# Transformer block: Toeplitz mixing, LoRA routing, quantised attention, mixture of experts

A Trainium2 kernel in raw Bass, and a series of changes to it. Each change is traced through the code, then its result is given.

The kernel holds eight 128-row blocks of `X` in SBUF and takes each through a Toeplitz mixing stage, a routed low-rank stage, attention with rounded inputs, and a two-group mixture of experts. SP issues most loads, the transposing DMAs of the expert inputs and the stores; PE multiplies and transposes into the eight banks of `PS`; ScalarE, VectorE and GpSimd share the elementwise work. The attention loop over `s` overlaps several rows, so most buffers have two slots chosen by `b % 2`, and the expert loop alternates `PS` banks 2, 3 with 4, 5 over 18 units. Every engine has its own instruction stream, and only counted semaphores such as `a_sub`, `a_sa`, `a_ex`, `e_h` and `e_ht` order one stream against another.

## The inputs

The reference program's inputs, by name, type and shape:

~~~text
x: float32 [8, 128, 256]
ctx_2048: float32 [8, 128, 256]
g_xattn: float32 [2]
g_ffn: float32 [2]
L0_xattn_ssm_kernel: float32 [16, 256]
L0_xattn_D: float32 [16]
L0_ffn_base_W: float32 [256, 256]
L0_ffn_router_W: float32 [32, 256]
L0_ffn_A: float32 [64, 256]
L0_ffn_B: float32 [256, 64]
L0_ffn_biases: float32 [64]
L1_xattn_wq: float32 [256, 256]
L1_xattn_bq: float32 [256]
L1_xattn_wkv: float32 [512, 256]
L1_xattn_bkv: float32 [512]
L1_xattn_wp: float32 [256, 256]
L1_xattn_bp: float32 [256]
L1_ffn_gate: float32 [8, 256]
L1_ffn_expert_bias: float32 [8]
L1_ffn_w1: float32 [8, 128, 256]
L1_ffn_w2: float32 [8, 256, 128]
L1_ffn_w3: float32 [8, 128, 256]
L1_ffn_shared_w1: float32 [128, 256]
L1_ffn_shared_w2: float32 [256, 128]
L1_ffn_shared_w3: float32 [128, 256]
~~~

## The kernel

This version passes the check below. Parts that the changes do not touch are left out, as marked.

~~~python
from contextlib import ExitStack
import concourse.bass as bass
from concourse import mybir
F32 = mybir.dt.float32
BF16 = mybir.dt.bfloat16
F16 = mybir.dt.float16
ALU = mybir.AluOpType
ACT = mybir.ActivationFunctionType
AX = mybir.AxisListType
P = 128
VW = 32
NB = 8
DM = 256
NH0, HD0 = 16, 8
NL = DM // P
NH1, HD1 = 16, 16
NR, RP, TOPK = 64, 2, 8
NE, HID = 8, 128
GT = 4
NG = NB // GT
EPS = 1e-5
QMAX = 127.0
SMIN = 1e-8
LORA = TOPK * 16.0 / TOPK
ROUND = 1.5 * 2.0 ** 23
HALF0 = 1536.0
ROUND_H = ROUND + 0x6600
GONE = -3.0e38
FULL = 3.0e38
NS = 14
RING = 6
XS = 8
BOTH = (3, 4, 5)
ROWS_AT = {1: (4, 5), 2: (6,), 3: (7,), 6: (8,), 7: (9,), 8: (10,), 9: (11, 12), 10: (13,), 11: (14,), 12: (15,)}
D_AT, BIAS_AT = 0, NH0
BV_AT = BIAS_AT + NR
BP_AT = BV_AT + DM
EB_AT = BP_AT + DM
G_AT = EB_AT + NE
ROWS = G_AT + 4
class Steps:
    def __init__(self, eng, sem):
        self.eng, self.sem, self.n = eng, sem, 0
    def mark(self, ins):
        ins.then_inc(self.sem, 1)
        self.n += 1
    def wait(self):
        self.eng.wait_ge(self.sem, self.n)
def build(nc, x, ctxr, kern, consts, rows, cols, wff, bt, wkv, wqp, gate, w1, w3, w2, sw1, sw3, sw2, out):
    with ExitStack() as ctx:
        def sb(name, shape, dt=F32):
            return ctx.enter_context(nc.sbuf_tensor(name, shape, dt))
        def sem(name):
            return ctx.enter_context(nc.semaphore(name))
        PS = ctx.enter_context(nc.psum_tensor("PS", [P, 8, 512], F32))
        X = sb("X", [P, NB, DM])
        CT = sb("CT", [P, NL, NB, P])
        T_R = sb("T_R", [P, NH0 * 2 * P])
# ... lines 59 to 61 left out
        WST = sb("WST", [P, 2, 2048])
        QT = sb("QT", [P, NL, NB, P])
        CON = sb("CON", [P, 2 * P + 2])
        ROW = sb("ROW", [P, ROWS])
        COL = sb("COL", [P, 4])
        WFF = sb("WFF", [P, NL, 352])
        BT = sb("BT", [NR, DM])
        WKV = sb("WKV", [P, NL, 2 * DM])
        WQP = sb("WQP", [P, 4, DM])
        IDB = sb("IDB", [P, P], BF16)
        IDH = sb("IDH", [P, P], F16)
        KP = sb("KP", [NH0, 384])
        lagged = nc.dram_tensor("lagged", [NH0, 384], F32).ap()
        TG = sb("TG", [P, 4])
        NMR = sb("NMR", [P, NB])
        MV = sb("MV", [P, NB, 2])
        ST6 = sb("ST6", [P, NB, 6])
        RS = sb("RS", [P, NB])
        LNV = sb("LNV", [P, NB])
        EPSC = sb("EPSC", [P, 1])
        HALFM = sb("HALFM", [P, 1])
        WS = sb("WS", [P, 4])
        WR = sb("WR", [P, 4])
        SWPB = sb("SWPB", [P, DM])
        BPG = sb("BPG", [P, DM])
        ONES = sb("ONES", [P, P])
        SM = sb("SM", [P, 512])
        I = CON[:, 0:P]
        T = T_R[:, :].rearrange("p (h c) -> p h c", h=NH0)
        J = CON[:, P:2 * P]
        KV = R1[:, 0:RING * 1024].rearrange("p (s c n) -> p s c n", s=RING, c=NL * NB)
        PR = R2[:, :].rearrange("p (c i h j) -> p c i h j", c=NL * NB, i=8, h=NH0)
        MASK = CON[:, 2 * P:2 * P + 2]
        def carve(region, at=0):
            at = [at]
            def take(n, dt=F32):
# ... lines 98 to 104 left out
        FZ = t(2 * DM).rearrange("p (a d) -> p a d", a=2)
        FZT = t(2 * DM).rearrange("p (a k n) -> p a k n", a=2, k=NL)
        FE = t(2 * 32).rearrange("p (a n) -> p a n", a=2)
        FE1 = t(2 * 32).rearrange("p (a n) -> p a n", a=2)
        FS = t(2 * 32).rearrange("p (a n) -> p a n", a=2)
        FL = t(2 * NR).rearrange("p (a n) -> p a n", a=2)
        FR = t(2 * NR).rearrange("p (a n) -> p a n", a=2)
        FSP = t(2 * NR).rearrange("p (a n) -> p a n", a=2)
        FM8 = t(2 * 8).rearrange("p (a n) -> p a n", a=2)
        FSUM = t(2)
        FRS = t(2)
        FMG = t(2 * NR).rearrange("p (a n) -> p a n", a=2)
        FMT = t(2 * P).rearrange("p (a n) -> p a n", a=2)
        t = carve(R1)
        KT = t(NB * 2 * P).rearrange("p (c b m) -> p c b m", b=NB, c=2)
        V = t(NB * NH1 * VW).rearrange("p (b h d) -> p b h d", b=NB, h=NH1)
# ... lines 121 to 126 left out
        GW = t(NL * NE).rearrange("p (k n) -> p k n", k=NL)
        HST = t(512)
        XPB = t(NB * DM).rearrange("p (b d) -> p b d", b=NB)
        Z0 = XPB
        t = carve(R3)
        WQI = t(4 * DM, BF16).rearrange("p (w k n) -> p w k n", w=2, k=NL)
        WQT = t(4 * DM).rearrange("p (a n) -> p a n", a=4)
        WQB = t(4 * DM, BF16).rearrange("p (a n) -> p a n", a=4)
        DG = t(2 * P).rearrange("p (a n) -> p a n", a=2)
        t = carve(R2)
        AZ = t(2 * DM).rearrange("p (a d) -> p a d", a=2)
        AT_ = t(2 * DM).rearrange("p (a d) -> p a d", a=2)
        ATH = AT_[:, :, :].rearrange("p a d -> p (a d)").bitcast(F16).rearrange("p (a d w) -> p a d w", a=2, w=2)
        AQT = t(2 * DM, BF16).rearrange("p (a k n) -> p a k n", a=2, k=NL)
        AQH = t(2 * DM).rearrange("p (a c n) -> p a c n", a=2, c=2)
        O = t(2 * DM).rearrange("p (a d) -> p a d", a=2)
        OT_ = t(2 * DM).rearrange("p (a d) -> p a d", a=2)
        OTH = OT_[:, :, :].rearrange("p a d -> p (a d)").bitcast(F16).rearrange("p (a d w) -> p a d w", a=2, w=2)
        OQT = t(2 * DM, BF16).rearrange("p (a k n) -> p a k n", a=2, k=NL)
        KBD = t(2 * 4 * P).rearrange("p (a c s m) -> p a c s m", a=2, c=2, s=2)
        SS = t(2 * 16 * P).rearrange("p (a k m) -> p a k m", a=2, k=16)
        ET = t(2 * 16 * P).rearrange("p (a k n) -> p a k n", a=2, k=16)
# ... lines 149 to 151 left out
        Y = t(2 * DM).rearrange("p (a d) -> p a d", a=2)
        OTS = t(2 * 512).rearrange("p (a n) -> p a n", a=2)
        t = carve(R2)
        MX = QT[:, :, :, :].rearrange("p a b n -> p (a b n)").rearrange("p (b d) -> p b d", b=NB)
        s_at = carve(SS[:, :, :, :].rearrange("p a k m -> p (a k m)"))
        XB = s_at(XS * GT * DM, BF16).rearrange("p (a b d) -> p a b d", a=XS, b=GT)
        s_at = carve(ET[:, :, :, :].rearrange("p a k n -> p (a k n)"))
        XBT = s_at(XS * NL * 512, BF16).rearrange("p (a j k n) -> p a j k n", a=XS, j=GT, k=NL)
        t2 = carve(CT[:, :, :, :].rearrange("p a b n -> p (a b n)"))
        MZT = t2(NG * NL * 512).rearrange("p (g k n) -> p g k n", g=NG, k=NL)
        HS = t(2 * 512).rearrange("p (a n) -> p a n", a=2)
        HT = t(2 * 512, BF16).rearrange("p (a n) -> p a n", a=2)
        AM, AS, AR = SM[:, 0:8], SM[:, 8:16], SM[:, 16:24]
        OM, OS, OR = SM[:, 24:32], SM[:, 32:40], SM[:, 40:48]
        MX1 = SM[:, 48:48 + 32].rearrange("p (a k) -> p a k", a=2)
        RO = SM[:, 80:80 + 32].rearrange("p (a k) -> p a k", a=2)
        take = carve(SM, 112)
        GE, GE1, GS, GM = (take(GT * NE).rearrange("p (b n) -> p b n", b=GT) for _ in range(4))
        GR, GL = (take(GT * NS).rearrange("p (b n) -> p b n", b=GT) for _ in range(2))
        GG = take(NB * NE).rearrange("p (b n) -> p b n", b=NB)
        L = {n: sem("ld_" + n) for n in ("x0", "x1", "kern", "lag", "g", "ctx", "ctx1", "k0", "k1", "k2", "k3", "con", "row", "col", "wff", "bt", "wkv",
# ... lines 173 to 251 left out
        o_sc = sem("o_sc")
        a_zp = sem("a_zp")
        o_qp = sem("o_qp")
        y_d, x3_d = sem("y_d"), sem("x3_d")
        m_ln, m_rs, m_z, m_tr, m_zt, m_gl, m_ge, m_gt = (sem(n) for n in (
            "m_ln",
            "m_rs",
# ... lines 259 to 271 left out
        e_xa, e_xd = sem("e_xa"), sem("e_xd")
        e_td = [sem("e_td%d" % n) for n in range(XS)]
        x4, stored = sem("x4"), sem("stored")
        last_si, last_ht, last_acc = sem("last_si"), sem("last_ht"), sem("last_acc")
        PREP = 9
        NPR = 5
        PAIRS = 44
        FOLD0 = 2
        FOLD_H = 10
        FOLD1 = 4
        WARM = 26
        FRT = 8
        AZT = 4
        ONT = 5
        LATE = 3
        MGT = 2 * GT + 4
        block = ctx.enter_context(nc.Block())
        AB = NL * NB
        CTH = CT[:, :, :, :].rearrange("p a b n -> p (a b) n")
        QTH = QT[:, :, :, :].rearrange("p a b n -> p (a b) n")
        def q_bank(b):
            return PS[:, 4 + b // 2, DM * (b % 2):DM * (b % 2) + DM]
        def upper(eng, h, lo=0, hi=AB):
            k = CTH[:, lo:hi, HD0 * h:HD0 * h + HD0]
            return eng.tensor_tensor(KV[:, h % RING, lo:hi, 0:32].rearrange("p c (i j) -> p c i j", i=4),
                                     k[:, :, 0:4].unsqueeze(3).to_broadcast([P, hi - lo, 4, 8]),
                                     k.unsqueeze(2).to_broadcast([P, hi - lo, 4, 8]), ALU.mult)
        def middle(eng, h, lo=0, hi=AB):
            k = CTH[:, lo:hi, HD0 * h + 4:HD0 * h + 8]
            return eng.tensor_tensor(KV[:, h % RING, lo:hi, 32:40].rearrange("p c (i j) -> p c i j", i=2),
                                     k[:, :, 0:2].unsqueeze(3).to_broadcast([P, hi - lo, 2, 4]),
                                     k.unsqueeze(2).to_broadcast([P, hi - lo, 2, 4]), ALU.mult)
        def lower(eng, h, lo=0, hi=AB):
            k = CTH[:, lo:hi, HD0 * h + 6:HD0 * h + 8]
            return eng.tensor_tensor(KV[:, h % RING, lo:hi, 40:44].rearrange("p c (i j) -> p c i j", i=2),
                                     k.unsqueeze(3).to_broadcast([P, hi - lo, 2, 2]),
                                     k.unsqueeze(2).to_broadcast([P, hi - lo, 2, 2]), ALU.mult)
        def f_bank(b):
            return 5 if b == NB - 1 else 2 + b % 2
        def route_bank(b):
            return 5 if b == NB - 1 else 6 + b % 2
        def v_bank(b):
            return 5 if b < NB - 2 else 4
        def a_bank(b):
            return 4 if b < 2 else 6
        def o_bank(b):
            return 6 if b < NB - LATE else (b - NB + LATE) % 2
        def acc(g, j):
            return PS[:, ((0, 1), (6, 0))[g][j // 2], DM * (j % 2):DM * (j % 2) + DM]
        GE_AT = 4
        LOG = 512 - GT * NE
        TC = [0, 2, 4, 10, NH0]
        PLAIN = 2
        UNITS = NG * (NE + 1)
        HALF = DM
        def gates_done(g):
            return MGT * (g + 1) - g
        def roots(b):
            return b if b < GT else b - 1
        def expert(v):
            return v - v // (NE + 1) - 1
        def unit(u):
            return u + 1 + u // NE
        @block.sync
        def _(sp):
            def lags(n, src):
                lo, hi = TC[n], TC[n + 1]
                sp.dma_start(T[:, lo:hi, :], bass.AP(src.tensor, lo * 384, [[1, P], [384, hi - lo], [1, 2 * P]])
                             ).then_inc(L["k%d" % n], 16)
            def rows_in(n):
                sp.dma_start(X[:, GT * n:GT * n + GT, :], x[:, GT * n:GT * n + GT, :]).then_inc(L["x%d" % n], 16)
            rows_in(0)
            rows_in(1)
            sp.dma_start(CT[:, 0, :, :], ctxr[:, 0, :, :]).then_inc(L["ctx"], 16)
            lags(0, kern)
            sp.dma_start(CT[:, 1, :, :], ctxr[:, 1, :, :]).then_inc(L["ctx1"], 16)
            sp.wait_ge(L["lag"], 16)
            lags(1, lagged)
            lags(2, lagged)
            lags(3, lagged)
            sp.dma_start(WKV[:, :, :], wkv).then_inc(L["wkv"], 16)
            sp.dma_start(WFF[:, :, :], wff).then_inc(L["wff"], 16)
            sp.dma_start(BT[:, :], bt).then_inc(L["bt"], 16)
            sp.dma_start(WST[:, 0, :].rearrange("p (k e n) -> p k e n", k=NL, e=NE), w1).then_inc(L["w1"], 16)
            sp.dma_start(WST[:, 1, :].rearrange("p (k e n) -> p k e n", k=NL, e=NE), w3).then_inc(L["w3"], 16)
            sp.wait_ge(wcast, 1)
            sp.dma_start(WST[:, 0, :].rearrange("p (e n) -> p e n", e=NE), w2).then_inc(L["w2"], 16)
            for name, dst, src in (("gate", GW, gate), ("sw1", SW1, sw1), ("sw3", SW3, sw3)):
                sp.dma_start(dst, src).then_inc(L[name], 16)
            sp.dma_start(SW2, sw2).then_inc(L["sw2"], 16)
            def store(b):
                sp.wait_ge(x4, b + 1)
                sp.dma_start(out[b], X[:, b, :]).then_inc(stored, 16)
            for u in range(NG * NE):
                if u == 0:
                    sp.wait_ge(a_pv, NB)
                sp.wait_ge(e_xb, 2 * (u + 1))
                late = sum(n <= u for n in BOTH)
                sp.wait_ge(e_xa, u + 1 + late)
                sp.wait_ge(e_xd, u + 1 - late)
                if u >= XS:
                    sp.wait_ge(e_h, 2 * (unit(u - XS) + 1))
                sp.dma_start(XBT[:, u % XS].rearrange("p j k n -> p (j k) n"),
                             XB[:, u % XS].rearrange("p j d -> p (j d)"), transpose=True).then_inc(e_td[u % XS], 16)
            for b in range(NB):
                store(b)
            sp.wait_ge(stored, 16 * NB)
        @block.gpsimd
        def _(pool):
            nc.gpsimd.memset(ONES[:, :], 1.0).then_inc(ones_s, 1)
            nc.gpsimd.memset(HALFM[:, :], -0.5).then_inc(ones_s, 1)
            nc.gpsimd.memset(EPSC[:, :], EPS).then_inc(ones_s, 1)
            nc.gpsimd.memset(GL[:, :, :], FULL).then_inc(ones_s, 1)
            pool.wait_ge(L["kern"], 16)
            nc.gpsimd.tensor_tensor(KP[:, P - 1:P], KP[:, P - 1:P], KP[:, 383:384], ALU.add).then_inc(lag0, 1)
            pool.wait_ge(L["ctx"], 16)
            upper(nc.gpsimd, 1, 0, NB).then_inc(kv_p, 1)
            middle(nc.gpsimd, 1, 0, NB).then_inc(kv_p, 1)
            lower(nc.gpsimd, 1, 0, NB).then_inc(kv_p, 1)
            pool.wait_ge(L["ctx1"], 16)
            upper(nc.gpsimd, 1, NB, AB).then_inc(kv_p, 1)
            middle(nc.gpsimd, 1, NB, AB).then_inc(kv_p, 1)
            lower(nc.gpsimd, 1, NB, AB).then_inc(kv_p, 1)
            for h in range(2, NH0):
                if h >= RING:
                    pool.wait_ge(conv, h - RING + 1)
                if h == 3:
                    pool.wait_ge(nmr, 2)
                upper(nc.gpsimd, h).then_inc(kv_p, 1)
                middle(nc.gpsimd, h).then_inc(kv_p, 1)
                lower(nc.gpsimd, h).then_inc(kv_p, 1)
            def bias_values(b):
                pool.wait_ge(vev, min(b, NB - 2) + 1)
# ... lines 405 to 419 left out
            def bias_rows(b):
                pool.wait_ge(x2, b + 1)
                nc.gpsimd.tensor_tensor(XPB[:, b, :], X[:, b, :], BPG[:, :], ALU.add).then_inc(xpb, 1)
            def rows(b):
                pool.wait_ge(a_rs, 2 * (b + 1))
                nc.gpsimd.tensor_scalar(NMR[:, b:b + 1], MV[:, b, 0:1], -1.0, None, ALU.mult).then_inc(a_zp, 1)
                pool.wait_ge(a_zq, b - 1)
                pool.wait_ge(a_zp, 2 * (b - GT) + 1)
                nc.gpsimd.tensor_scalar(AZ[:, b % 2, :], X[:, b, :], NMR[:, b:b + 1], RS[:, b:b + 1],
                                        ALU.add, ALU.mult).then_inc(a_zp, 1)
            def o_round(b):
                pool.wait_ge(o_n, ONT * (b + 1))
                if b >= 2:
                    pool.wait_ge(o_tr, b - 1)
                nc.gpsimd.tensor_scalar(OT_[:, b % 2, :], O[:, b % 2, :], OR[:, b:b + 1], ROUND_H,
                                        ALU.mult, ALU.add).then_inc(o_qp, 1)
            def finish(b):
                pool.wait_ge(o_y, b + 1)
                nc.gpsimd.tensor_tensor(Y[:, b % 2, :], Y[:, b % 2, :], SWPB[:, :], ALU.mult).then_inc(o_sc, 1)
                pool.wait_ge(o_sc, b + 1)
                nc.gpsimd.tensor_tensor(X[:, b, :], Y[:, b % 2, :], XPB[:, b, :], ALU.add).then_inc(x3, 1)
            def late_rstd(b):
                pool.wait_ge(m_ln, 2 * (b + 1))
                nc.gpsimd.tensor_scalar(LNV[:, b:b + 1], MV[:, b, 1:2], EPS, None, ALU.add).then_inc(m_rp, 1)
                pool.wait_ge(m_rp, 2 * roots(b) + 1)
                nc.gpsimd.tensor_tensor(RS[:, b:b + 1], LNV[:, b:b + 1], HALFM[:, 0:1], ALU.pow).then_inc(m_rp, 1)
            def expert_rows(u):
                g, e = divmod(u, NE)
# ... lines 448 to 450 left out
                if u >= XS:
                    pool.wait_ge(e_td[u % XS], 16 * (u // XS))
                for j in range(2):
                    b = GT * g + j
# ... lines 455 to 469 left out
            for b in range(FOLD0, NB):
# ... lines 471 to 473 left out
                if b == FOLD0 + 3:
                    pool.wait_ge(conv, NH0)
                    nc.gpsimd.memset(V[:, :, :, 16:17], 1.0).then_inc(v_ones, 1)
                    nc.gpsimd.memset(V[:, :, :, 17:VW], 0.0).then_inc(v_ones, 1)
            fold_again(FOLD1)
            fold_again(FOLD1 + 1)
# ... lines 480 to 502 left out
                bias_rows(b)
                if b >= 4:
                    o_round(b - 4)
            for b in (1, 2):
                late_rstd(b)
                finish(b + 1)
                o_round(b + 3)
# ... lines 510 to 522 left out
        def _(act):
# ... lines 524 to 530 left out
            def rstd(sem_in, count, lo, hi, done, base):
                act.wait_ge(sem_in, count)
                nc.scalar.activation(LNV[:, lo:hi], MV[:, lo:hi, 1:2].rearrange("p a b -> p (a b)"), ACT.Ln,
                                     bias=EPSC[:, 0:1]).then_inc(done, 1)
                act.wait_ge(done, base + 1)
                nc.scalar.activation(RS[:, lo:hi], LNV[:, lo:hi], ACT.Exp, scale=-0.5).then_inc(done, 1)
            for n in range(2):
                rstd(ln0, NB * (n + 1), GT * n, GT * n + GT, rstd0, 2 * n)
                if n == 1:
                    act.wait_ge(L["row"], 16)
                    nc.scalar.activation(TG[:, :], ROW[:, G_AT:G_AT + 4], ACT.Exp, scale=2.0).then_inc(gates, 1)
                act.wait_ge(nmr, n + 1)
                for b in range(GT * n, GT * n + GT):
# ... lines 544 to 548 left out
            for b in range(GT, NB):
                act.wait_ge(qtr, b + 2 - b % 2)
                nc.scalar.activation(QT[:, :, b, :], q_bank(b).rearrange("p (a n) -> p a n", a=NL), ACT.Copy,
                                     scale=TG[:, 0:1]).then_inc(qt_a, 1)
            act.wait_ge(L["con"], 16)
            nc.scalar.copy(IDB[:, :], I).then_inc(idb, 1)
            nc.scalar.copy(IDH[:, :], I).then_inc(idb, 1)
            nc.scalar.activation(BPG[:, :], ROW[:, BP_AT:BP_AT + DM], ACT.Copy, scale=TG[:, 1:2]).then_inc(bpg, 1)
            for n, (name, src, dst) in enumerate((("w1", WST[:, 0, :], W1), ("w3", WST[:, 1, :], W3),
                                                  ("w2", WST[:, 0, :], W2))):
# ... lines 559 to 573 left out
            act.wait_ge(swp, 1)
            nc.scalar.activation(SWPB[:, :], PS[:, 7, 0:DM], ACT.Copy, scale=TG[:, 1:2]).then_inc(v_dg, 1)
            def keys_out(u):
                g, c = divmod(u, 2)
                act.wait_ge(ktr, u + 1)
                nc.scalar.activation(KT[:, c, GT * g:GT * g + GT, :],
                                     PS[:, 4, :].rearrange("p (b m) -> p b m", b=GT),
                                     ACT.Identity, bias=COL[:, 2 + c:3 + c]).then_inc(kev, 1)
            def values_out(b):
                if b == 0:
                    act.wait_ge(v_ones, 2)
                act.wait_ge(vtr, b + 1)
                if b == NB - 2:
                    nc.scalar.copy(V[:, b:NB, :, 0:HD1],
                                   PS[:, v_bank(b), :].rearrange("p (b h d) -> p b h d", b=2, h=NH1)).then_inc(vev, 1)
                    return
                nc.scalar.copy(V[:, b, :, 0:HD1], PS[:, v_bank(b), 0:DM].rearrange("p (h d) -> p h d", h=NH1)
                               ).then_inc(vev, 1)
            def f_rstd(b):
                rstd(f_ln, 2 * (b + 1), b, b + 1, f_rs, 2 * b)
# ... lines 594 to 598 left out
            def f_exp(b):
                act.wait_ge(f_mm, b + 1)
                nc.scalar.activation(FE[:, b % 2, :], PS[:, route_bank(b), 0:32], ACT.Exp, scale=-1.0
                                     ).then_inc(f_ex, 1)
            def f_mev(b):
                act.wait_ge(f_mt, b + 1)
                nc.scalar.activation(FMT[0:NR, b % 2, :], PS[0:NR, f_bank(b), 0:P], ACT.Copy, scale=LORA
                                     ).then_inc(f_me, 1)
            def a_rstd(b):
                rstd(a_ln, 2 * (b + 1), b, b + 1, a_rs, 2 * b)
            def a_zq_(b):
                act.wait_ge(a_z, AZT * (b + 1) - max(0, b + 1 - GT))
                if b >= 2:
                    act.wait_ge(a_tr, b - 1)
                nc.scalar.activation(AT_[:, b % 2, :], AZ[:, b % 2, :], ACT.Copy, bias=ROUND_H, scale=AR[:, b:b + 1]
                                     ).then_inc(a_zq, 1)
            def a_zt_(b):
                act.wait_ge(a_tr, b + 1)
                nc.scalar.activation(AQT[:, b % 2, :, :],
                                     PS[:, a_bank(b), 0:P].bitcast(F16).rearrange("p (k n) -> p k n", k=NL),
                                     ACT.Copy, bias=-HALF0).then_inc(a_zt, 1)
            def a_q0_(b):
                act.wait_ge(a_mm, b + 1)
                nc.scalar.activation(Q0[:, b % 2, :], PS[:, a_bank(b), P:P + DM], ACT.Copy, scale=AS[:, b:b + 1]
                                     ).then_inc(a_q0, 1)
            def a_q_(b):
                act.wait_ge(a_qt, b + 1)
                for c in range(2):
                    nc.scalar.activation(AQH[:, b % 2, c, :], PS[:, a_bank(b), P * c:P * c + P], ACT.Identity,
                                         bias=COL[:, c:c + 1], scale=WS[:, c:c + 1]).then_inc(a_q, 1)
            def a_last_subtract(b):
                act.wait_ge(a_mx, 2 * b + 2)
                if b >= 2:
                    act.wait_ge(a_et, 4 * (b - 1))
                for j in range(4):
                    h = 12 + j
                    nc.scalar.activation(SS[:, b % 2, h, :], PS[:, 3, P * j:P * j + P], ACT.Identity,
                                         bias=MX1[:, b % 2, h:h + 1]).then_inc(a_sa, 1)
            def a_exp(b, k):
                act.wait_ge(a_et, 4 * b + k + 1)
                nc.scalar.activation(ET[:, b % 2, 4 * k:4 * k + 4, :],
                                     PS[:, 4 + k % 2, :].rearrange("p (h n) -> p h n", h=4), ACT.Exp
                                     ).then_inc(a_ex, 1)
            def o_pe_(b):
                act.wait_ge(a_pv, b + 1)
                nc.scalar.copy(OTS[:, b % 2, :], PS[:, 7, :]).then_inc(o_pe, 1)
            def o_q_(b):
                act.wait_ge(o_n, ONT * (b + 1))
                if b >= 2:
                    act.wait_ge(o_tr, b - 1)
# ... lines 649 to 656 left out
            def o_ev_(b):
                act.wait_ge(o_tr, b + 1)
                nc.scalar.activation(OQT[:, b % 2, :, :],
                                     PS[:, o_bank(b), 0:P].bitcast(F16).rearrange("p (k n) -> p k n", k=NL),
                                     ACT.Copy, bias=-HALF0).then_inc(o_ev, 1)
            def m_rstd(b):
                rstd(m_ln, 2 * (b + 1), b, b + 1, m_rs, 0)
            def m_zt_(b):
                act.wait_ge(m_tr, b + 1)
                nc.scalar.copy(MZT[:, b // GT, :, P * (b % GT):P * (b % GT) + P],
                               PS[:, 6, 0:DM].rearrange("p (k n) -> p k n", k=NL)).then_inc(m_zt, 1)
# ... lines 668 to 708 left out
            for s in range(NB):
# ... lines 710 to 713 left out
                    values_out(NB - 2)
                if s >= 1:
                    a_exp(s - 1, 0)
                if s + 2 < NB:
                    a_q0_(s + 2)
                if s >= 1:
                    a_exp(s - 1, 1)
                if s >= 1:
                    a_last_subtract(s)
                if s + 2 < NB:
                    a_q_(s + 2)
                if 1 <= s < NB - 4:
# ... lines 726 to 728 left out
                    a_exp(s - 1, 3)
                if s >= 3:
                    o_ev_(s - 3)
                if s + 3 < NB:
                    a_zq_(s + 3)
                if s == NB - 1:
                    m_rstd(NB - 5)
                if s >= 3:
# ... lines 737 to 741 left out
            def last_rows(u):
# ... lines 743 to 747 left out
                if u >= XS:
                    act.wait_ge(e_td[u % XS], 16 * (u // XS))
                nc.scalar.activation(XB[:, u % XS, GT - 1, :], MX[:, b, :], ACT.Copy, scale=GG[:, b, e:e + 1]
                                     ).then_inc(e_xa, 1)
# ... lines 752 to 754 left out
            def silu(v):
                act.wait_ge(e_h, 2 * v + 1)
                if v >= 2:
                    act.wait_ge(e_ht, v - 1)
                nc.scalar.activation(HS[:, v % 2, :], PS[:, 2 + 2 * (v % 2), :], ACT.Silu).then_inc(e_si, 1)
            a_exp(NB - 1, 0)
            a_exp(NB - 1, 1)
# ... lines 762 to 778 left out
            for v in range(1, UNITS - 1):
# ... lines 780 to 784 left out
                if v in (1, 2, 3):
                    m_zt_(NB - 4 + v)
            v = UNITS - 1
            act.wait_ge(e_h, 2 * v + 1)
            act.wait_ge(e_ht, v - 1)
            for n in range(2):
                at = slice(HALF * n, HALF * n + HALF)
                nc.scalar.activation(HS[:, v % 2, at], PS[:, 2 + 2 * (v % 2), at], ACT.Silu).then_inc(last_si, 1)
        @block.vector
        def _(dve):
            V_ = nc.vector
            st = Steps(dve, ln0)
            def toeplitz(h):
                if h in TC:
                    dve.wait_ge(L["k%d" % TC.index(h)], 16)
                V_.scalar_tensor_tensor(T[:, h, 0:P], J, ROW[:, D_AT + h:D_AT + h + 1], T[:, h, 0:P],
                                        ALU.mult, ALU.add).then_inc(toep, 1)
            def q_out(b):
                dve.wait_ge(qtr, b + 2 - b % 2)
                V_.tensor_scalar(QT[:, :, b, :], q_bank(b).rearrange("p (a n) -> p a n", a=NL),
                                 TG[:, 0:1], None, ALU.mult).then_inc(qt, 1)
            def units_of(h):
                if h == 0:
# ... lines 808 to 811 left out
                C = PS[:, at:at + 2, :].rearrange("p a (b c) -> p (a b) c", b=NB)
                q = QTH[:, :, HD0 * h:HD0 * h + HD0]
                CU = C[:, :, 0:32].rearrange("p c (i j) -> p c i j", i=4)
                CM = C[:, :, 32:40].rearrange("p c (i j) -> p c i j", i=2)
# ... lines 816 to 879 left out
            def f_x1(b):
                dve.wait_ge(isum, b + 1)
                V_.tensor_tensor(X[:, b, :], X[:, b, :], PS[:, b % 2, 0:DM], ALU.add).then_inc(x1, 1)
            def f_stats(b, k):
                if k == 0:
# ... lines 885 to 921 left out
            def f_out(b):
                dve.wait_ge(f_lo, b + 1)
                V_.scalar_tensor_tensor(X[:, b, :], PS[:, 6 + b % 2, 96:352], TG[:, 2:3], X[:, b, :], ALU.mult,
                                        ALU.add).then_inc(x2, 1)
            s_al, s_az, s_on = Steps(dve, a_ln), Steps(dve, a_z), Steps(dve, o_n)
            def a_stats(b, k):
# ... lines 928 to 933 left out
            def a_quant(b, k):
# ... lines 935 to 938 left out
                elif k == 0:
                    dve.wait_ge(a_rs, 2 * (b + 1))
                    if b >= 2:
                        dve.wait_ge(a_zq, b - 1)
                    s.mark(V_.tensor_scalar(AZ[:, a, :], X[:, b, :], MV[:, b, 0:1], RS[:, b:b + 1],
                                            ALU.subtract, ALU.mult))
# ... lines 945 to 958 left out
                V_.tensor_reduce(MX1[:, b % 2, 8 * c:8 * c + 8], S4[:, 8 * c:8 * c + 8, :], AX.X, ALU.max, negate=True
                                 ).then_inc(a_mx, 1)
            def a_subtract(b, c):
                a, ks = b % 2, slice(8 * c, (8, 12)[c])
                dve.wait_ge(a_mx, 2 * b + c + 1)
                if b >= 2:
                    dve.wait_ge(a_et, 4 * (b - 2) + 2 * c + 2)
                n = (8, 4)[c]
                V_.tensor_tensor(SS[:, a, ks, :], S4[:, ks, :], MX1[:, a, ks].unsqueeze(2).to_broadcast([P, n, P]),
                                 ALU.add).then_inc(a_sub, 1)
            def o_norm(b, k):
                a, s = b % 2, s_on
                o = PS[:, 7, :].rearrange("p (h d) -> p h d", h=NH1)
                s.wait()
                if k == 0:
                    dve.wait_ge(o_nt, b + 1)
                    s.mark(V_.reciprocal(RO[:, a, :], o[:, :, 16:17].rearrange("p h d -> p (h d)")))
                elif k == 1:
                    if b >= 2:
                        dve.wait_ge(o_qp, b - 1)
                    s.mark(V_.tensor_tensor(O[:, a, :].rearrange("p (h d) -> p h d", h=NH1), o[:, :, 0:16],
                                            RO[:, a, :].unsqueeze(2).to_broadcast([P, NH1, HD1]), ALU.mult))
                elif k == 2:
                    s.mark(V_.tensor_reduce(OM[:, b:b + 1], O[:, a, :], AX.X, ALU.max, apply_absolute_value=True))
                elif k == 3:
                    s.mark(V_.tensor_scalar(OS[:, b:b + 1], OM[:, b:b + 1], 1.0 / QMAX, SMIN, ALU.mult, ALU.max))
                else:
                    s.mark(V_.reciprocal(OR[:, b:b + 1], OS[:, b:b + 1]))
# ... lines 987 to 997 left out
            def m_rows(b):
                if b == GT - 1:
                    dve.wait_ge(m_rs, 2)
                else:
                    dve.wait_ge(m_rp, 2 * (roots(b) + 1))
                V_.tensor_scalar(MX[:, b, :], X[:, b, :], MV[:, b, 0:1], RS[:, b:b + 1], ALU.subtract, ALU.mult
                                 ).then_inc(m_z, 1)
# ... lines 1005 to 1119 left out
            def finish(b):
                dve.wait_ge(xpb, b + 1)
                dve.wait_ge(y_d, b - (NB - LATE) + 1)
                V_.tensor_tensor(X[:, b, :], Y[:, b % 2, :], XPB[:, b, :], ALU.add).then_inc(x3_d, 1)
            def third_rows(u):
                g, e = divmod(u, NE)
                b = GT * g + 2
                dve.wait_ge(m_gt, gates_done(g))
                if u == 0:
                    dve.wait_ge(a_et, 4 * NB)
                if u >= XS:
                    dve.wait_ge(e_td[u % XS], 16 * (u // XS))
                V_.tensor_scalar(XB[:, u % XS, 2, :], MX[:, b, :], GG[:, b, e:e + 1], 1.0, ALU.mult, ALU.mult
                                 ).then_inc(e_xd, 1)
            def product(v):
                dve.wait_ge(e_h, 2 * v + 2)
                dve.wait_ge(e_si, v + 1)
                if v >= 2:
                    dve.wait_ge(e_acc, v - 1)
                dst = HT[:, v % 2, :] if v % (NE + 1) >= 1 else HST
                V_.tensor_tensor(dst, HS[:, v % 2, :], PS[:, 3 + 2 * (v % 2), :], ALU.mult).then_inc(e_ht, 1)
            dve.wait_ge(ones_s, 4)
            m_rows(NB - 5)
            o_norm(NB - 2, 0)
            o_norm(NB - 2, 1)
# ... lines 1145 to 1176 left out
            for v in range(2, UNITS):
                g, e = divmod(v, NE + 1)
                if v == UNITS - 1:
                    dve.wait_ge(e_h, 2 * v + 2)
                    dve.wait_ge(e_acc, v - 1)
                    for n in range(2):
                        at = slice(HALF * n, HALF * n + HALF)
                        dve.wait_ge(last_si, n + 1)
                        V_.tensor_tensor(HT[:, v % 2, at], HS[:, v % 2, at], PS[:, 3 + 2 * (v % 2), at], ALU.mult
                                         ).then_inc(last_ht, 1)
                    for j in range(GT):
                        b = GT * g + j
                        dve.wait_ge(last_acc, j // 2 + 1)
                        V_.scalar_tensor_tensor(X[:, b, :], acc(g, j), TG[:, 3:4], X[:, b, :], ALU.mult, ALU.add
                                                ).then_inc(x4, 1)
                    break
                product(v)
                if v == 2:
# ... lines 1195 to 1201 left out
                for u in ROWS_AT.get(v, ()):
                    if u not in BOTH:
                        third_rows(u)
                if v == NE + 1:
                    g = 0
                    dve.wait_ge(e_acc, NE + 1)
                    for j in range(GT):
                        b = GT * g + j
                        V_.scalar_tensor_tensor(X[:, b, :], acc(g, j),
                                                TG[:, 3:4], X[:, b, :], ALU.mult, ALU.add).then_inc(x4, 1)
        @block.tensor
        def _(pe):
            M = nc.tensor.matmul
            TR = nc.tensor.transpose
            def warm():
                M(PS[:, 3, 0:P], ONES[:, :], ONES[:, :], start=True, stop=True)
# ... lines 1218 to 1339 left out
            def f_mid_t(b):
                pe.wait_ge(f_rt, FRT * (b + 1))
                TR(PS[0:NR, f_bank(b), 0:P], FMG[:, b % 2, :], I).then_inc(f_mt, 1)
            def f_lora(b):
                pe.wait_ge(f_me, b + 1)
                M(PS[:, 6 + b % 2, 96:352], FMT[0:NR, b % 2, :], BT[:, :], start=False, stop=True,
                  skip_group_check=True).then_inc(f_lo, 1)
            pe.wait_ge(L["wff"], 16)
            pe.wait_ge(L["bt"], 16)
            def chain_free(s):
                if s >= 6:
                    pe.wait_ge(m_zt, s - 5)
                elif s >= 4:
                    pe.wait_ge(o_y, s - 3)
                elif s >= 1:
                    pe.wait_ge(a_q, 2 * (s + 2))
                elif s == 0:
                    pe.wait_ge(x2, NB - 1)
                elif s == -1:
                    pe.wait_ge(a_q, 2)
                else:
                    pe.wait_ge(kev, 2 * NG)
            def a_transpose(b):
                pe.wait_ge(a_zq, b + 1)
                chain_free(b - 2)
                for k in range(NL):
                    at = 64 * k
                    ins = TR(PS[:, a_bank(b), at:at + 64].bitcast(F16), ATH[:, b % 2, P * k:P * k + P, 0], IDH[:, :])
                ins.then_inc(a_tr, 1)
            def a_project(b):
                pe.wait_ge(a_zt, b + 1)
# ... lines 1371 to 1374 left out
            def a_q_transpose(b):
                pe.wait_ge(a_q0, b + 1)
                for c in range(2):
                    ins = TR(PS[:, a_bank(b), P * c:P * c + P], Q0[:, b % 2, P * c:P * c + P], I)
                ins.then_inc(a_qt, 1)
# ... lines 1380 to 1391 left out
            def a_scores(b):
                pe.wait_ge(a_q, 2 * (b + 1))
                pe.wait_ge(kbd, 2 * (b + 1))
                pe.wait_ge(a_sub, 2 * b)
                pe.wait_ge(a_sa, 4 * b)
                for c in range(2):
                    for r in range(4):
                        rows = slice(VW * r, VW * r + VW)
                        ins = M(PS[:, r, 2 * P * c:2 * P * c + 2 * P], AQH[rows, b % 2, c, :],
                                KBD[rows, b % 2, c].rearrange("p s m -> p (s m)"), start=True, stop=True)
                ins.then_inc(a_s, 1)
            def a_turn(b, k):
                if k < 3:
                    pe.wait_ge(a_sub, 2 * b + k // 2 + 1)
                else:
                    pe.wait_ge(a_sa, 4 * (b + 1))
                if b == 0:
                    pe.wait_ge(*((vev, NB - 1), (f_me, NB))[k % 2])
                if 4 * b + k >= 2:
                    pe.wait_ge(a_ex, 4 * b + k - 1)
                for h in range(4):
                    ins = TR(PS[:, 4 + k % 2, P * h:P * h + P], SS[:, b % 2, 4 * k + h, :], I)
                ins.then_inc(a_et, 1)
            def place(h):
                return 4 * (h % 8 // 2) + 2 * (h // 8) + h % 2
            def a_values(b, k):
                if b >= 1 and k == 0:
                    pe.wait_ge(o_n, ONT * (b - 1) + 2)
                elif k == 0:
                    pe.wait_ge(x2, NB)
# ... lines 1422 to 1433 left out
            def o_transpose(b):
# ... lines 1435 to 1442 left out
                elif b < NB - 1:
                    pe.wait_ge(a_sub, 2 * NB - 1)
                else:
                    pe.wait_ge(y_d, 1)
# ... lines 1447 to 1505 left out
            def m_logits(g, lo, hi):
                if g == 0:
                    pe.wait_ge(L["gate"], 16)
                pe.wait_ge(m_zt, GT * g + hi)
                for j in range(lo, hi):
                    for k in range(NL):
                        at = LOG + NE * j
                        ins = M(PS[:, 6, at:at + NE], MZT[:, g, k, P * j:P * j + P], GW[:, k, :],
                                start=(k == 0), stop=(k == NL - 1))
                if hi == GT:
                    ins.then_inc(m_gl, 1)
            for s in range(NB):
# ... lines 1518 to 1533 left out
                    a_q_transpose(s + 2)
                if s >= 1:
                    a_turn(s - 1, 2)
                    a_turn(s - 1, 3)
                if s >= 1 and s + 1 < NB:
                    a_scores(s + 1)
                if s == NB - 1:
                    m_logits(0, 0, 2)
                if s >= 3:
                    o_transpose(s - 3)
# ... lines 1544 to 1553 left out
            def e_hidden(v, n):
                g, e = divmod(v, NE + 1)
                if e >= 1 and n == 0:
                    pe.wait_ge(e_td[expert(v) % XS], 16 * (expert(v) // XS + 1))
                if v >= 2:
                    pe.wait_ge((e_si, e_ht)[n], v - 1)
                elif n == 0 and v == 0:
                    pe.wait_ge(a_sub, 2 * NB)
                    pe.wait_ge(a_sa, 4 * NB)
                elif n == 0:
                    pe.wait_ge(a_ex, 4 * NB)
                w, sw = ((W1, SW1), (W3, SW3))[n]
                for k in range(NL):
                    lhs = w[:, k, e - 1, :] if e >= 1 else sw[:, k, :]
                    rhs = XBT[:, expert(v) % XS, :, k, :] if e >= 1 else MZT[:, g, k, :]
                    ins = M(PS[:, 2 + 2 * (v % 2) + n, :], lhs, rhs, start=(k == 0), stop=(k == NL - 1))
                ins.then_inc(e_h, 1)
            def e_out(v):
                g, e = divmod(v, NE + 1)
                if v < UNITS - 1:
                    pe.wait_ge(e_ht, v + 1)
                if v == 0:
                    pe.wait_ge(y_d, LATE)
                elif e == 0:
                    pe.wait_ge(m_ge, NG)
                for j in range(GT):
                    if e == 0 and g == 1 and j == 2:
                        pe.wait_ge(x4, 2)
                    if v == UNITS - 1 and j % 2 == 0:
                        pe.wait_ge(last_ht, j // 2 + 1)
                    src = HT[:, v % 2, :] if e >= 1 else HST
                    ins = M(acc(g, j), src[:, P * j:P * j + P],
                            W2[:, e - 1, :] if e >= 1 else SW2, start=(e == 0 and j % 2 == 0),
                            stop=(e == NE), skip_group_check=True)
                    if v == UNITS - 1 and j % 2 == 1:
                        ins.then_inc(last_acc, 1)
                if v < UNITS - 1:
                    ins.then_inc(e_acc, 1)
# ... lines 1592 to 1614 left out
            e_hidden(1, 1)
            for v in range(1, UNITS + 1):
                if v < UNITS:
                    if v >= 2:
                        e_hidden(v, 0)
                        e_hidden(v, 1)
                if v == GE_AT:
# ... lines 1622 to 1627 left out
_OUT = ((8, 128, 256), "float32")
def kernel(**inputs):
# ... lines 1630 to 1632 left out
    def chunks(w):
        return np.ascontiguousarray(w.reshape(-1, P, w.shape[-1]).transpose(1, 0, 2))
# ... lines 1635 to 1665 left out
    args = [nc.dram_tensor(k, v.shape, mybir.dt.from_np(v.dtype), kind="ExternalInput").ap() for k, v in a.items()]
    y = nc.dram_tensor("y", _OUT[0], F32, kind="ExternalOutput").ap()
# ... lines 1668 to 1671 left out
~~~

## The check

Each version is built for the chip and then run in the instruction-level simulator with its race detector on. The run must end, and the outputs must be finite and agree with the reference within bounds. A version can fail by a data race (a PSUM bank conflict among them), a semaphore race, a deadlock, NaN or inf, wrong values, a read of memory that it has not written, or a refusal by the build. The simulator fills memory that was never written with NaN and refuses most reads of bytes that still belong to an earlier tile.

## Change 1, to the kernel above

~~~diff
--- before.py
+++ after.py
@@ -252,6 +252,7 @@
         o_sc = sem("o_sc")
         a_zp = sem("a_zp")
         o_qp = sem("o_qp")
+        a_zqp = sem("a_zqp")
         y_d, x3_d = sem("y_d"), sem("x3_d")
         m_ln, m_rs, m_z, m_tr, m_zt, m_gl, m_ge, m_gt = (sem(n) for n in (
             "m_ln",
@@ -285,6 +286,8 @@
         ONT = 5
         LATE = 3
         MGT = 2 * GT + 4
+        SUB = 10
+        NSA = NH1 - SUB
         block = ctx.enter_context(nc.Block())
         AB = NL * NB
         CTH = CT[:, :, :, :].rearrange("p a b n -> p (a b) n")
@@ -423,10 +426,18 @@
             def rows(b):
                 pool.wait_ge(a_rs, 2 * (b + 1))
                 nc.gpsimd.tensor_scalar(NMR[:, b:b + 1], MV[:, b, 0:1], -1.0, None, ALU.mult).then_inc(a_zp, 1)
-                pool.wait_ge(a_zq, b - 1)
+                if b < GT + 2:
+                    pool.wait_ge(a_zq, b - 1)
+                else:
+                    pool.wait_ge(a_zqp, b - GT - 1)
                 pool.wait_ge(a_zp, 2 * (b - GT) + 1)
                 nc.gpsimd.tensor_scalar(AZ[:, b % 2, :], X[:, b, :], NMR[:, b:b + 1], RS[:, b:b + 1],
                                         ALU.add, ALU.mult).then_inc(a_zp, 1)
+            def a_round(b):
+                pool.wait_ge(a_z, AZT * (b + 1) - (b + 1 - GT))
+                pool.wait_ge(a_tr, b - 1)
+                nc.gpsimd.tensor_scalar(AT_[:, b % 2, :], AZ[:, b % 2, :], AR[:, b:b + 1], ROUND_H,
+                                        ALU.mult, ALU.add).then_inc(a_zqp, 1)
             def o_round(b):
                 pool.wait_ge(o_n, ONT * (b + 1))
                 if b >= 2:
@@ -503,6 +514,8 @@
                 bias_rows(b)
                 if b >= 4:
                     o_round(b - 4)
+                if 3 <= b < NB - 1:
+                    a_round(b + 1)
             for b in (1, 2):
                 late_rstd(b)
                 finish(b + 1)
@@ -607,7 +620,7 @@
             def a_rstd(b):
                 rstd(a_ln, 2 * (b + 1), b, b + 1, a_rs, 2 * b)
             def a_zq_(b):
-                act.wait_ge(a_z, AZT * (b + 1) - max(0, b + 1 - GT))
+                act.wait_ge(a_z, AZT * (b + 1))
                 if b >= 2:
                     act.wait_ge(a_tr, b - 1)
                 nc.scalar.activation(AT_[:, b % 2, :], AZ[:, b % 2, :], ACT.Copy, bias=ROUND_H, scale=AR[:, b:b + 1]
@@ -630,9 +643,11 @@
                 act.wait_ge(a_mx, 2 * b + 2)
                 if b >= 2:
                     act.wait_ge(a_et, 4 * (b - 1))
-                for j in range(4):
-                    h = 12 + j
-                    nc.scalar.activation(SS[:, b % 2, h, :], PS[:, 3, P * j:P * j + P], ACT.Identity,
+                for h in (*range(12, NH1), *range(SUB, 12)):
+                    j = h % 4
+                    if h == SUB:
+                        act.wait_ge(a_sub, 2 * b + 2)
+                    nc.scalar.activation(SS[:, b % 2, h, :], PS[:, h // 4, P * j:P * j + P], ACT.Identity,
                                          bias=MX1[:, b % 2, h:h + 1]).then_inc(a_sa, 1)
             def a_exp(b, k):
                 act.wait_ge(a_et, 4 * b + k + 1)
@@ -714,12 +729,11 @@
                     values_out(NB - 2)
                 if s >= 1:
                     a_exp(s - 1, 0)
+                    a_last_subtract(s)
                 if s + 2 < NB:
                     a_q0_(s + 2)
                 if s >= 1:
                     a_exp(s - 1, 1)
-                if s >= 1:
-                    a_last_subtract(s)
                 if s + 2 < NB:
                     a_q_(s + 2)
                 if 1 <= s < NB - 4:
@@ -729,8 +743,8 @@
                     a_exp(s - 1, 3)
                 if s >= 3:
                     o_ev_(s - 3)
-                if s + 3 < NB:
-                    a_zq_(s + 3)
+                if s == 0:
+                    a_zq_(GT - 1)
                 if s == NB - 1:
                     m_rstd(NB - 5)
                 if s >= 3:
@@ -959,11 +973,11 @@
                 V_.tensor_reduce(MX1[:, b % 2, 8 * c:8 * c + 8], S4[:, 8 * c:8 * c + 8, :], AX.X, ALU.max, negate=True
                                  ).then_inc(a_mx, 1)
             def a_subtract(b, c):
-                a, ks = b % 2, slice(8 * c, (8, 12)[c])
+                a, ks = b % 2, slice(8 * c, (8, SUB)[c])
                 dve.wait_ge(a_mx, 2 * b + c + 1)
                 if b >= 2:
                     dve.wait_ge(a_et, 4 * (b - 2) + 2 * c + 2)
-                n = (8, 4)[c]
+                n = (8, SUB - 8)[c]
                 V_.tensor_tensor(SS[:, a, ks, :], S4[:, ks, :], MX1[:, a, ks].unsqueeze(2).to_broadcast([P, n, P]),
                                  ALU.add).then_inc(a_sub, 1)
             def o_norm(b, k):
@@ -1360,7 +1374,10 @@
                 else:
                     pe.wait_ge(kev, 2 * NG)
             def a_transpose(b):
-                pe.wait_ge(a_zq, b + 1)
+                if b < GT:
+                    pe.wait_ge(a_zq, b + 1)
+                else:
+                    pe.wait_ge(a_zqp, b - GT + 1)
                 chain_free(b - 2)
                 for k in range(NL):
                     at = 64 * k
@@ -1393,7 +1410,7 @@
                 pe.wait_ge(a_q, 2 * (b + 1))
                 pe.wait_ge(kbd, 2 * (b + 1))
                 pe.wait_ge(a_sub, 2 * b)
-                pe.wait_ge(a_sa, 4 * b)
+                pe.wait_ge(a_sa, NSA * b)
                 for c in range(2):
                     for r in range(4):
                         rows = slice(VW * r, VW * r + VW)
@@ -1403,8 +1420,8 @@
             def a_turn(b, k):
                 if k < 3:
                     pe.wait_ge(a_sub, 2 * b + k // 2 + 1)
-                else:
-                    pe.wait_ge(a_sa, 4 * (b + 1))
+                if k >= 2:
+                    pe.wait_ge(a_sa, NSA * b + (NSA, 4)[k - 2])
                 if b == 0:
                     pe.wait_ge(*((vev, NB - 1), (f_me, NB))[k % 2])
                 if 4 * b + k >= 2:
~~~

The change moves the later rows' rounding of `AZ` into `AT_` to GpSimd under `a_zqp`, and moves heads 10 and 11 of the subtraction from VectorE to ScalarE, raising `a_sa` to six per row. Two things are to be checked: whether `a_last_subtract` has finished reading `PS` banks 2 and 3 before `e_hidden` writes them, and whether `a_round`'s place in GpSimd's queue leaves no circular wait.

`e_hidden(0, 0)` and `e_hidden(0, 1)` write `PS` banks 2 and 3, and the first still waits for `a_sa` 4 * 8 = 32. Six increments a row make 48, so the 32nd falls in row 5, and `a_sub` 16 covers VectorE only. Every `e_hidden` call follows the `s` loop, however, and at `s = 7` PE issues `a_turn(6, 3)`, which waits for `a_ex` 4 * 6 + 3 - 1 = 26. That increment is `a_exp(6, 1)`, queued on ScalarE behind `a_last_subtract(7)`. The Trainium skill (PSUM — Partial Sum Buffer) states that ScalarE's queue is strict FIFO, so row 7's reads are over.

`a_round(4)` to `a_round(7)` are issued at `b` 3 to 6. Row r needs VectorE's scale and `a_tr` r - 1, the transpose of row r - 2. For rows 6 and 7 that transpose needs `a_zqp` 1 and 2, given two turns earlier in this queue; for rows 4 and 5 it needs ScalarE's `a_zq`. `o_round(0)` to `o_round(2)`, directly ahead of rows 5 to 7, serve rows below `GT`, whose transposes also use `a_zq`. None of these waits points at a later `a_round`.

Verdict: it passes the check.

Result: the version passed the check.

## Change 2, to the kernel above

~~~diff
--- before.py
+++ after.py
@@ -272,6 +272,7 @@
         e_xa, e_xd = sem("e_xa"), sem("e_xd")
         e_td = [sem("e_td%d" % n) for n in range(XS)]
         x4, stored = sem("x4"), sem("stored")
+        last_h = sem("last_h")
         last_si, last_ht, last_acc = sem("last_si"), sem("last_ht"), sem("last_acc")
         PREP = 9
         NPR = 5
@@ -317,7 +318,7 @@
         def o_bank(b):
             return 6 if b < NB - LATE else (b - NB + LATE) % 2
         def acc(g, j):
-            return PS[:, ((0, 1), (6, 0))[g][j // 2], DM * (j % 2):DM * (j % 2) + DM]
+            return PS[:, ((0, 1), (7, 6))[g][j // 2], DM * (j % 2):DM * (j % 2) + DM]
         GE_AT = 4
         LOG = 512 - GT * NE
         TC = [0, 2, 4, 10, NH0]
@@ -328,6 +329,10 @@
             return MGT * (g + 1) - g
         def roots(b):
             return b if b < GT else b - 1
+        def last_bank(n, w):
+            return (4, 0)[n] + w
+        def sums(g, n):
+            return PS[:, ((0, 1), (7, 6))[g][n], :]
         def expert(v):
             return v - v // (NE + 1) - 1
         def unit(u):
@@ -360,7 +365,7 @@
                 sp.dma_start(dst, src).then_inc(L[name], 16)
             sp.dma_start(SW2, sw2).then_inc(L["sw2"], 16)
             def store(b):
-                sp.wait_ge(x4, b + 1)
+                sp.wait_ge(x4, b // 2 + 1)
                 sp.dma_start(out[b], X[:, b, :]).then_inc(stored, 16)
             for u in range(NG * NE):
                 if u == 0:
@@ -785,11 +790,11 @@
                 if v in (1, 2, 3):
                     m_zt_(NB - 4 + v)
             v = UNITS - 1
-            act.wait_ge(e_h, 2 * v + 1)
             act.wait_ge(e_ht, v - 1)
             for n in range(2):
                 at = slice(HALF * n, HALF * n + HALF)
-                nc.scalar.activation(HS[:, v % 2, at], PS[:, 2 + 2 * (v % 2), at], ACT.Silu).then_inc(last_si, 1)
+                act.wait_ge(last_h, 2 * n + 1)
+                nc.scalar.activation(HS[:, v % 2, at], PS[:, last_bank(n, 0), 0:HALF], ACT.Silu).then_inc(last_si, 1)
         @block.vector
         def _(dve):
             V_ = nc.vector
@@ -1138,6 +1143,9 @@
                     dve.wait_ge(e_acc, v - 1)
                 dst = HT[:, v % 2, :] if v % (NE + 1) >= 1 else HST
                 V_.tensor_tensor(dst, HS[:, v % 2, :], PS[:, 3 + 2 * (v % 2), :], ALU.mult).then_inc(e_ht, 1)
+            def last_sums(g, n):
+                x = X[:, GT * g + 2 * n:GT * g + 2 * n + 2, :].rearrange("p b d -> p (b d)")
+                V_.scalar_tensor_tensor(x, sums(g, n), TG[:, 3:4], x, ALU.mult, ALU.add).then_inc(x4, 1)
             dve.wait_ge(ones_s, 4)
             m_rows(NB - 5)
             o_norm(NB - 2, 0)
@@ -1177,18 +1185,16 @@
             for v in range(2, UNITS):
                 g, e = divmod(v, NE + 1)
                 if v == UNITS - 1:
-                    dve.wait_ge(e_h, 2 * v + 2)
                     dve.wait_ge(e_acc, v - 1)
                     for n in range(2):
                         at = slice(HALF * n, HALF * n + HALF)
+                        dve.wait_ge(last_h, 2 * n + 2)
                         dve.wait_ge(last_si, n + 1)
-                        V_.tensor_tensor(HT[:, v % 2, at], HS[:, v % 2, at], PS[:, 3 + 2 * (v % 2), at], ALU.mult
+                        V_.tensor_tensor(HT[:, v % 2, at], HS[:, v % 2, at], PS[:, last_bank(n, 1), 0:HALF], ALU.mult
                                          ).then_inc(last_ht, 1)
-                    for j in range(GT):
-                        b = GT * g + j
-                        dve.wait_ge(last_acc, j // 2 + 1)
-                        V_.scalar_tensor_tensor(X[:, b, :], acc(g, j), TG[:, 3:4], X[:, b, :], ALU.mult, ALU.add
-                                                ).then_inc(x4, 1)
+                    for n in range(2):
+                        dve.wait_ge(last_acc, n + 1)
+                        last_sums(g, n)
                     break
                 product(v)
                 if v == 2:
@@ -1202,13 +1208,9 @@
                 for u in ROWS_AT.get(v, ()):
                     if u not in BOTH:
                         third_rows(u)
-                if v == NE + 1:
-                    g = 0
+                if v in (NE + 3, NE + 5):
                     dve.wait_ge(e_acc, NE + 1)
-                    for j in range(GT):
-                        b = GT * g + j
-                        V_.scalar_tensor_tensor(X[:, b, :], acc(g, j),
-                                                TG[:, 3:4], X[:, b, :], ALU.mult, ALU.add).then_inc(x4, 1)
+                    last_sums(0, (v - NE - 3) // 2)
         @block.tensor
         def _(pe):
             M = nc.tensor.matmul
@@ -1568,6 +1570,19 @@
                     rhs = XBT[:, expert(v) % XS, :, k, :] if e >= 1 else MZT[:, g, k, :]
                     ins = M(PS[:, 2 + 2 * (v % 2) + n, :], lhs, rhs, start=(k == 0), stop=(k == NL - 1))
                 ins.then_inc(e_h, 1)
+            def last_hidden():
+                v = UNITS - 1
+                u = expert(v)
+                pe.wait_ge(e_td[u % XS], 16 * (u // XS + 1))
+                pe.wait_ge(e_ht, v - 1)
+                for n in range(2):
+                    if n == 1:
+                        pe.wait_ge(x4, 2)
+                    for i, w in enumerate((W1, W3)):
+                        for k in range(NL):
+                            ins = M(PS[:, last_bank(n, i), 0:HALF], w[:, k, NE - 1, :],
+                                    XBT[:, u % XS, 2 * n:2 * n + 2, k, :], start=(k == 0), stop=(k == NL - 1))
+                        ins.then_inc(last_h, 1)
             def e_out(v):
                 g, e = divmod(v, NE + 1)
                 if v < UNITS - 1:
@@ -1575,10 +1590,9 @@
                 if v == 0:
                     pe.wait_ge(y_d, LATE)
                 elif e == 0:
+                    pe.wait_ge(o_n, ONT * (NB - 1) + 2)
                     pe.wait_ge(m_ge, NG)
                 for j in range(GT):
-                    if e == 0 and g == 1 and j == 2:
-                        pe.wait_ge(x4, 2)
                     if v == UNITS - 1 and j % 2 == 0:
                         pe.wait_ge(last_ht, j // 2 + 1)
                     src = HT[:, v % 2, :] if e >= 1 else HST
@@ -1615,7 +1629,9 @@
             e_hidden(1, 1)
             for v in range(1, UNITS + 1):
                 if v < UNITS:
-                    if v >= 2:
+                    if v == UNITS - 1:
+                        last_hidden()
+                    elif v >= 2:
                         e_hidden(v, 0)
                         e_hidden(v, 1)
                 if v == GE_AT:
~~~

The change computes the last unit's hidden values in two halves under `last_h`, moves the second group's accumulators to `PS` banks 7 and 6, and adds results two rows at a time. Two things are to be checked: whether `PS` banks 0 and 1 are drained before `last_hidden` writes its second half, and whether all earlier readers of banks 7 and 6 finish before `e_out` starts there.

`last_bank(1, w)` puts the second half in banks 0 and 1, behind `pe.wait_ge(x4, 2)`. Those banks hold group 0's sums. VectorE issues `last_sums(0, 0)` at unit 11 and `last_sums(0, 1)` at unit 13, both after `e_acc` 9, so after `e_out(0)` to `e_out(8)`. Each reads one whole bank and adds one to `x4`, so count 2 means that both banks are drained. From PE, products up to unit 13 need `e_hidden` calls up to unit 13 and, for `e_acc` 12, `e_out` calls up to unit 11, which PE issues before unit 17, so no circle forms.

Group 1 starts in `e_out(9)`, in bank 7 at `j = 0` and bank 6 at `j = 2`. Bank 7 held attention sums, which `o_norm` reads at steps 0 and 1; the wait for `o_n` 5 * 7 + 2 = 37 is met when step 1 of row 7 completes. ScalarE's copy `o_pe_(7)` is earlier, since `o_norm(7, 0)` awaits the turned sums through `o_nt` 8. For bank 6, group 1's `m_logits` waits for all eight `m_zt` copies, and `pe.wait_ge(m_ge, NG)` stands behind both groups' logits. That wait already guarded bank 6 at `j = 0` of this unit. Both banks are free.

Verdict: it passes the check.

Result: the version passed the check.

## Change 3, on top of change 1

~~~diff
--- before.py
+++ after.py
@@ -643,10 +643,8 @@
                 act.wait_ge(a_mx, 2 * b + 2)
                 if b >= 2:
                     act.wait_ge(a_et, 4 * (b - 1))
-                for h in (*range(12, NH1), *range(SUB, 12)):
+                for h in range(SUB, NH1):
                     j = h % 4
-                    if h == SUB:
-                        act.wait_ge(a_sub, 2 * b + 2)
                     nc.scalar.activation(SS[:, b % 2, h, :], PS[:, h // 4, P * j:P * j + P], ACT.Identity,
                                          bias=MX1[:, b % 2, h:h + 1]).then_inc(a_sa, 1)
             def a_exp(b, k):
@@ -1421,7 +1419,7 @@
                 if k < 3:
                     pe.wait_ge(a_sub, 2 * b + k // 2 + 1)
                 if k >= 2:
-                    pe.wait_ge(a_sa, NSA * b + (NSA, 4)[k - 2])
+                    pe.wait_ge(a_sa, NSA * b + (NSA - 4, NSA)[k - 2])
                 if b == 0:
                     pe.wait_ge(*((vev, NB - 1), (f_me, NB))[k % 2])
                 if 4 * b + k >= 2:
@@ -1551,9 +1549,10 @@
                     a_q_transpose(s + 2)
                 if s >= 1:
                     a_turn(s - 1, 2)
-                    a_turn(s - 1, 3)
                 if s >= 1 and s + 1 < NB:
                     a_scores(s + 1)
+                if s >= 1:
+                    a_turn(s - 1, 3)
                 if s == NB - 1:
                     m_logits(0, 0, 2)
                 if s >= 3:
@@ -1576,7 +1575,7 @@
                     pe.wait_ge((e_si, e_ht)[n], v - 1)
                 elif n == 0 and v == 0:
                     pe.wait_ge(a_sub, 2 * NB)
-                    pe.wait_ge(a_sa, 4 * NB)
+                    pe.wait_ge(a_sa, NSA * NB)
                 elif n == 0:
                     pe.wait_ge(a_ex, 4 * NB)
                 w, sw = ((W1, SW1), (W3, SW3))[n]
~~~

The change has ScalarE subtract heads 10 to 15 in ascending order without the `a_sub` wait, adjusts the `a_sa` thresholds, and issues `a_scores(s + 1)` before `a_turn(s - 1, 3)`. Two things are to be checked: whether `a_scores` can meet its waits before that `a_turn` is issued, and whether ScalarE and VectorE stay ordered in their accesses to `PS` bank 2.

`a_scores(s + 1)` asks for `a_sub` 2(s + 1) and `a_sa` 6(s + 1), the subtractions of row s. `a_subtract(s, 1)` and `a_last_subtract(s)` in turn ask for `a_et` 4(s - 1), the turns of rows up to s - 2, while `a_turn(s - 1, 3)` supplies `a_et` 4s. The scores can therefore go ahead of that turn.

Head h lies in bank `h // 4`, so bank 2 holds heads 8 to 11. In row 0, VectorE's `a_subtract(0, 1)` reads heads 8 and 9 of it after `a_mx` 2. `a_last_subtract(0)` waits for the same `a_mx` 2 and, with `range(SUB, NH1)`, reads head 10 first, also in bank 2. `a_mx` 2 proves only that VectorE's maximum is done; its subtraction comes after that. The diff deletes `act.wait_ge(a_sub, 2 * b + 2)`, and the remaining `a_et` wait skips row 0 and otherwise counts older rows.

One increment thus releases both engines onto bank 2, on all 128 partitions. The Trainium skill (PSUM — Partial Sum Buffer) counts two reads by different engines in one bank and quadrant as a collision, even on disjoint columns.

Verdict: it fails with a data race.

Result: the version failed with a data race.

~~~text
PsumBankConflict: PSUM bank conflict (core 0): Activation READ(PS) and the earlier DVE READ(PS) both use PSUM bank 2, partitions 0-31, and nothing orders them: the earlier instruction is DVE instruction #251 and engine Activation is only synchronized with DVE instructions through #249. Two engines may not access one 2048-byte PSUM bank within the same 32-partition quadrant at the same time, reads included and whether or not their bytes overlap (here partitions 0-127 on DVE and 0-127 on Activation): the bank is one single-ported RAM per partition and the hardware does not arbitrate. On trn2 the NEFF runs to completion and NRT reports TRAINIUM_NC_ERROR_TYPE_PSUM_COLLISION (NRT_EXEC_COMPLETED_WITH_ERR, code 1004), a colliding read can return corrupted data and a colliding Activation or DVE write is mostly dropped; measured for every pairing of a PE write, an Activation read or write and a DVE read or write in one block, clean across quadrants and across banks. Order the two with a semaphore wait, or put them on different banks. (neuron-cc's scheduler fences such pairs, in a pass concourse does not run; Tile serializes the accesses to each PSUM bank.)
[cut]
~~~

## Change 4, on top of change 1

~~~diff
--- before.py
+++ after.py
@@ -1410,7 +1410,7 @@
                 pe.wait_ge(a_q, 2 * (b + 1))
                 pe.wait_ge(kbd, 2 * (b + 1))
                 pe.wait_ge(a_sub, 2 * b)
-                pe.wait_ge(a_sa, NSA * b)
+                pe.wait_ge(a_sa, 4 * b)
                 for c in range(2):
                     for r in range(4):
                         rows = slice(VW * r, VW * r + VW)
@@ -1420,8 +1420,8 @@
             def a_turn(b, k):
                 if k < 3:
                     pe.wait_ge(a_sub, 2 * b + k // 2 + 1)
-                if k >= 2:
-                    pe.wait_ge(a_sa, NSA * b + (NSA, 4)[k - 2])
+                else:
+                    pe.wait_ge(a_sa, 4 * (b + 1))
                 if b == 0:
                     pe.wait_ge(*((vev, NB - 1), (f_me, NB))[k % 2])
                 if 4 * b + k >= 2:
@@ -1551,9 +1551,10 @@
                     a_q_transpose(s + 2)
                 if s >= 1:
                     a_turn(s - 1, 2)
-                    a_turn(s - 1, 3)
                 if s >= 1 and s + 1 < NB:
                     a_scores(s + 1)
+                if s >= 1:
+                    a_turn(s - 1, 3)
                 if s == NB - 1:
                     m_logits(0, 0, 2)
                 if s >= 3:
@@ -1576,7 +1577,7 @@
                     pe.wait_ge((e_si, e_ht)[n], v - 1)
                 elif n == 0 and v == 0:
                     pe.wait_ge(a_sub, 2 * NB)
-                    pe.wait_ge(a_sa, 4 * NB)
+                    pe.wait_ge(a_sa, NSA * NB)
                 elif n == 0:
                     pe.wait_ge(a_ex, 4 * NB)
                 w, sw = ((W1, SW1), (W3, SW3))[n]
~~~

The change sets the `a_sa` waits in `a_scores` and `a_turn` to four per row, sets `e_hidden`'s to `NSA * NB`, and issues `a_scores(s + 1)` before `a_turn(s - 1, 3)`. Two things are to be checked: whether `a_turn` reads each `SS` head only after ScalarE has written it, and whether `a_scores` overwrites `PS` banks 2 and 3 only after `a_last_subtract` has read them.

ScalarE subtracts heads 12 to 15 first and heads 10 and 11 last. `a_turn(b, 2)` reads heads 8 to 11 and now waits for `a_sub` 2b + 2, which counts VectorE's heads only; `a_turn(b, 3)` waits for `a_sa` 4(b + 1) against six increments a row. Both also wait on `a_ex`, at k = 2 for 4b + 1, which is `a_exp(b, 0)`. ScalarE issues that behind `a_last_subtract(b)` in a strict FIFO queue, so the `SS` heads are written before either turn reads them.

`a_scores(1)` rewrites banks 0 to 3, one for each `r`, after `a_sub` 2 and `a_sa` 4. Row 0 gives six `a_sa` increments, and the fourth is head 15. Heads 10 and 11 are then still to be read from bank 2, held back by `act.wait_ge(a_sub, 2 * b + 2)`, and the same `a_sub` 2 lets PE go. The `r = 2` matmul writes bank 2 with increments 5 and 6 outstanding. `a_q` and `kbd` count the matmul's inputs, not these reads, so PE's write and ScalarE's reads of bank 2 are unordered.

Verdict: it fails with a data race.

Result: the version failed with a data race.

~~~text
PsumBankConflict: PSUM bank conflict (core 0): PE WRITE(PS) and the earlier Activation READ(PS) both use PSUM bank 2, partitions 0-31, and nothing orders them: the earlier instruction is Activation instruction #119 and engine PE is only synchronized with Activation instructions through #117. Two engines may not access one 2048-byte PSUM bank within the same 32-partition quadrant at the same time, reads included and whether or not their bytes overlap (here partitions 0-127 on Activation and 0-127 on PE): the bank is one single-ported RAM per partition and the hardware does not arbitrate. On trn2 the NEFF runs to completion and NRT reports TRAINIUM_NC_ERROR_TYPE_PSUM_COLLISION (NRT_EXEC_COMPLETED_WITH_ERR, code 1004), a colliding read can return corrupted data and a colliding Activation or DVE write is mostly dropped; measured for every pairing of a PE write, an Activation read or write and a DVE read or write in one block, clean across quadrants and across banks. Order the two with a semaphore wait, or put them on different banks. (neuron-cc's scheduler fences such pairs, in a pass concourse does not run; Tile serializes the accesses to each PSUM bank.)
[cut]
~~~

## Change 5, on top of change 1

~~~diff
--- before.py
+++ after.py
@@ -1421,7 +1421,7 @@
                 if k < 3:
                     pe.wait_ge(a_sub, 2 * b + k // 2 + 1)
                 if k >= 2:
-                    pe.wait_ge(a_sa, NSA * b + (NSA, 4)[k - 2])
+                    pe.wait_ge(a_sa, NSA * b + (NSA - 4, NSA)[k - 2])
                 if b == 0:
                     pe.wait_ge(*((vev, NB - 1), (f_me, NB))[k % 2])
                 if 4 * b + k >= 2:
@@ -1551,9 +1551,10 @@
                     a_q_transpose(s + 2)
                 if s >= 1:
                     a_turn(s - 1, 2)
-                    a_turn(s - 1, 3)
                 if s >= 1 and s + 1 < NB:
                     a_scores(s + 1)
+                if s >= 1:
+                    a_turn(s - 1, 3)
                 if s == NB - 1:
                     m_logits(0, 0, 2)
                 if s >= 3:
@@ -1576,7 +1577,7 @@
                     pe.wait_ge((e_si, e_ht)[n], v - 1)
                 elif n == 0 and v == 0:
                     pe.wait_ge(a_sub, 2 * NB)
-                    pe.wait_ge(a_sa, 4 * NB)
+                    pe.wait_ge(a_sa, NSA * NB)
                 elif n == 0:
                     pe.wait_ge(a_ex, 4 * NB)
                 w, sw = ((W1, SW1), (W3, SW3))[n]
~~~

The change makes `a_turn` wait for two `a_sa` increments at `k = 2` and six at `k = 3`, raises `e_hidden`'s wait, and issues `a_scores(s + 1)` before `a_turn(s - 1, 3)`. Two things are to be checked: whether `a_scores` can meet its waits ahead of that `a_turn`, and whether the increments counted at `k = 2` cover the `SS` heads it transposes.

`a_scores(s + 1)` waits for `a_sub` 2(s + 1), `a_sa` 6(s + 1) and `a_q` 2(s + 2). The last comes from `a_q_(s + 1)`, issued by ScalarE a step earlier. `a_last_subtract(s)` stands directly behind `a_exp(s - 1, 0)`, which needs `a_turn(s - 1, 0)`, and itself asks for `a_et` 4(s - 1); `a_subtract(s, 1)` asks for the same count. `a_turn(s - 1, 3)` supplies `a_et` 4s, first wanted by `a_exp(s - 1, 3)`, which ScalarE issues after `a_last_subtract(s)`. None of these waits leads back to the turn behind the scores.

`a_turn(b, 2)` transposes heads 8 to 11 after `a_sa` 6b + 2. In ScalarE's order those two increments are heads 12 and 13, so this count does not cover heads 10 and 11. The same call waits for `a_ex` 4b + 1, however, which is `a_exp(b, 0)`, issued after step b and so behind that step's `a_last_subtract(b)`. Row 0's subtraction is earlier still, since `a_scores(1)` needs its six increments before row 1 can follow. By the strict FIFO order that the Trainium skill (PSUM — Partial Sum Buffer) gives for ScalarE, all six heads are written first.

Verdict: it passes the check.

Result: the version passed the check.
